# A change to a kernel

A Trainium2 kernel in Tile. Each change is traced through the code before it is run; then its result is given, and at the end why.

## The inputs

From the reference program:

~~~python
kernel_name = 'mk_flamingo_gated_d1_seqx_r4_4e5f4d'
~~~

The reference program's inputs, by name, type and shape:

~~~text
x: float32 [8, 256, 512]
ctx_2048: float32 [8, 256, 512]
mask_BxS2_bk0: bool [8, 256]
g_xattn: float32 [1]
g_ffn: float32 [1]
L0_ffn_w_router: float32 [8, 512]
L0_ffn_w_gate: float32 [8, 192, 512]
L0_ffn_w_up: float32 [8, 192, 512]
L0_ffn_w_down: float32 [8, 512, 192]
~~~

## The kernel

This version passes the check below.

~~~python
import math
from contextlib import ExitStack
import concourse.bass as bass
import concourse.tile as tile
from concourse import mybir
from concourse.masks import make_identity
from concourse._compat import with_exitstack
FP = mybir.dt.float32
I32 = mybir.dt.int32
U32 = mybir.dt.uint32
AF = mybir.ActivationFunctionType
ALU = mybir.AluOpType
AX = mybir.AxisListType
PSUM = bass.MemoryType.PSUM
DRAM = bass.MemoryType.DRAM
PE, DVE, ACT, POOL, SP = (getattr(mybir.EngineType, n) for n in ("PE", "DVE", "Activation", "Pool", "SP"))
P = 128
B, S, D, M = 8, 256, 512, 256
E, I = 8, 192
T = B * S
TT = S // P
NT = T // P
HC = D // P
MC = M // P
IH = I // 2
EJ = E + 1
NL = 2 * EJ
LT = T // P
NQ = NT + E - 1
Q2 = 32
NS = Q2 + NQ
CV = 64
NP = B // 2
N0 = NT + 3
EPS = 1e-5
SC = 1.0 / math.sqrt(D)
BIG = 1e30
@with_exitstack
def gated_xattn_moe(ctx: ExitStack, tc: tile.TileContext, x, xT, ctxn, ctxT, mask, maskT, g_x, g_f, wr, wgu, wd, out):
    nc = tc.nc
    const = ctx.enter_context(tc.tile_pool(name="const", bufs=1))
    wp = ctx.enter_context(tc.tile_pool(name="w", bufs=1))
    xp = ctx.enter_context(tc.tile_pool(name="x", bufs=NT))
    cp = ctx.enter_context(tc.tile_pool(name="ctx", bufs=3))
    wk = ctx.enter_context(tc.tile_pool(name="work", bufs=1))
    sm_ = ctx.enter_context(tc.tile_pool(name="small", bufs=4))
    rt = ctx.enter_context(tc.tile_pool(name="route", bufs=1))
    ps = ctx.enter_context(tc.tile_pool(name="ps", bufs=8, space=PSUM))
    dr = ctx.enter_context(tc.tile_pool(name="dr", bufs=1, space=DRAM))
    apart = []
    def make(pool, size, tag, bufs, shape, name):
        if not apart:
            return pool.tile(shape, FP, tag=tag, bufs=bufs, name=name)
        key = "bank" if tag == "ps" else name.split("_")[0]
        if key not in apart[0]:
            apart[0][key] = pool.tile([P, size], FP, tag=tag, bufs=bufs, name=name)
        n = math.prod(shape[1:])
        v = apart[0][key][0:shape[0], 0:n]
        return v if len(shape) == 2 else v.rearrange("p (a b) -> p a b", a=shape[1])
    def row(shape, name):
        return make(wk, 512, "row", 12, shape, name)
    def half(shape, name):
        return make(wk, 256, "half", 8, shape, name)
    def chunks(shape, name):
        return make(wk, 512, "xT", 4, shape, name)
    def bank(shape, name):
        return make(ps, 512, "ps", 8, shape, name)
    ident = const.tile([P, P], FP, name="ident")
    make_identity(nc, ident)
    ones = const.tile([P, P], FP, name="ones")
    nc.gpsimd.memset(ones, 1.0)
    halves = const.tile([P, 2], FP, name="halves")
    nc.gpsimd.memset(halves[:, 0:1], 0.5)
    nc.gpsimd.memset(halves[:, 1:2], -0.5)
    mhalf = halves[:, 1:2]
    warm = const.tile([P, 2], FP, name="warm")
    nc.scalar.activation(warm, halves, AF.Exp)
    slot = const.tile([P, CV], FP, name="slot")
    nc.gpsimd.iota(slot, pattern=[[1, CV]], base=0, channel_multiplier=0, allow_small_or_imprecise_dtypes=True)
    mval = const.tile([P, MC], FP, name="mval")
    nc.gpsimd.iota(mval, pattern=[[P, MC]], base=0, channel_multiplier=1, allow_small_or_imprecise_dtypes=True)
    mk0 = const.tile([P, B, MC], FP, name="mk0")
    nc.gpsimd.memset(mk0, 0.0)
    goff = const.tile([P, NP], FP, name="goff")
    for h in range(2):
        nc.gpsimd.iota(goff[h * CV:(h + 1) * CV, :], pattern=[[2 * M, NP]], base=h * M, channel_multiplier=0,
                       allow_small_or_imprecise_dtypes=True)
    below = const.tile([P, P], FP, name="below")
    nc.gpsimd.affine_select(out=below, in_=ones, pattern=[[1, P]], compare_op=ALU.is_gt, fill=0.0,
                            base=0, channel_multiplier=-1)
    rest = const.tile([P, P], FP, name="rest")
    nc.gpsimd.affine_select(out=rest, in_=ones, pattern=[[-1, P]], compare_op=ALU.is_ge, fill=0.0,
                            base=0, channel_multiplier=1)
    ecol = const.tile([P, 2, EJ], FP, name="ecol")
    nc.gpsimd.iota(ecol, pattern=[[0, 2], [1, EJ]], base=0, channel_multiplier=0, allow_small_or_imprecise_dtypes=True)
    lbase = const.tile([1, NL], FP, name="lbase")
    nc.gpsimd.iota(lbase, pattern=[[T, NL]], base=0, channel_multiplier=0, allow_small_or_imprecise_dtypes=True)
    ltile = const.tile([P, NL], FP, name="ltile")
    nc.gpsimd.iota(ltile, pattern=[[-LT, NL]], base=0, channel_multiplier=0, allow_small_or_imprecise_dtypes=True)
    nc.gpsimd.tensor_scalar(ltile[:, E:EJ], ltile[:, E:EJ], float(Q2), None, ALU.add)
    keep = const.tile([P, NL], FP, name="keep")
    nc.gpsimd.memset(keep, 1.0)
    nc.gpsimd.memset(keep[:, E:EJ], 0.0)
    qv = const.tile([P, 1], FP, name="qv")
    nc.gpsimd.iota(qv, pattern=[[0, 1]], base=0, channel_multiplier=1, allow_small_or_imprecise_dtypes=True)
    iw = const.tile([P, NT, 2, 4], FP, name="iw")
    nc.gpsimd.memset(iw, 0.0)
    nc.gpsimd.iota(iw[:, :, :, 0], pattern=[[P, NT], [0, 2]], base=0, channel_multiplier=1,
                   allow_small_or_imprecise_dtypes=True)
    none = const.tile([P, NL * LT, 4], FP, name="none")
    nc.gpsimd.memset(none, 0.0)
    nc.gpsimd.memset(none[:, :, 0:1], float(T))
    prs = [[const.tile([P, 2, CV], FP, name=f"pr_{h}_{t}") for t in range(TT)] for h in range(2)]
    for h in range(2):
        for t in range(TT):
            nc.gpsimd.memset(prs[h][t], 0.0)
    mk8 = const.tile([P, B, MC], maskT.dtype, name="mk8")
    nc.sync.dma_start(out=mk8, in_=maskT)
    xs = [xp.tile([P, D], FP, tag="xt", name=f"x_{i}") for i in range(NT)]
    xTs = []
    def load_batch(b):
        t = cp.tile([P, HC, S], FP, tag="xT", bufs=3, name=f"xT_{b}")
        nc.sync.dma_start(out=t, in_=xT[b])
        xTs.append(t)
        for i in range(b * TT, (b + 1) * TT):
            nc.sync.dma_start(out=xs[i], in_=x[i * P:(i + 1) * P, :])
    load_batch(0)
    gates = const.tile([P, 2], FP, name="gates")
    nc.sync.dma_start(out=gates[:, 0:1], in_=g_x.unsqueeze(0).broadcast_to([P, 1]))
    nc.sync.dma_start(out=gates[:, 1:2], in_=g_f.unsqueeze(0).broadcast_to([P, 1]))
    tg = const.tile([P, 2], FP, name="tg")
    hg = const.tile([P, 1], FP, name="hg")
    wr_sb = wp.tile([P, HC, E], FP, name="wr_sb")
    nc.sync.dma_start(out=wr_sb, in_=wr)
    load_batch(1)
    load_batch(2)
    GU, DN = HC * 2 * I, 2 * D
    wgu_sb = wp.tile([P, E * GU], FP, name="wgu_sb")
    wd_sb = wp.tile([IH, E * DN], FP, name="wd_sb")
    def load_expert(e):
        nc.sync.dma_start(out=wgu_sb[:, e * GU:(e + 1) * GU], in_=wgu[:, e * GU:(e + 1) * GU])
        nc.sync.dma_start(out=wd_sb[:, e * DN:(e + 1) * DN], in_=wd[:, e * DN:(e + 1) * DN])
    xn_d = dr.tile([T + 1, D], FP, name="xn_d")
    acc_d = dr.tile([T + 1, D], FP, name="acc_d")
    list_d = dr.tile([NL * T, 4], FP, name="list_d")
    mx = rt.tile([P, NT, 8], FP, name="mx")
    ix = rt.tile([P, NT, 8], U32, name="ix")
    rank = bank([P, NL], "rank")
    KEEP = {}
    spacer = const.tile([1, 1], FP, name="spacer")
    def stats(src, nm):
        st = sm_.tile([P, 6], FP, tag="st", name=f"st_{nm}")
        nc.vector.bn_stats(st, src)
        mv = sm_.tile([P, 2], FP, tag="mv", name=f"mv_{nm}")
        nc.vector.bn_aggr(mv, st)
        return mv
    def turned(src, nm):
        pt = bank([P, HC, P], f"pt_{nm}")
        for c in range(HC):
            nc.tensor.transpose(pt[:, c, :], src[:, c * P:(c + 1) * P], ident)
        dst = chunks([P, HC, P], f"xT_{nm}")
        nc.scalar.copy(dst, pt)
        return dst
    cnt = rt.tile([P, B], FP, name="cnt")
    vgt = rt.tile([P, B], FP, name="vgt")
    many = rt.tile([1, 1], I32, name="many")
    gid = rt.tile([P, NP], U32, name="gid")
    cns = [cp.tile([P, D], FP, name=f"cn_{p}", tag="cn", bufs=NP) for p in range(NP)]
    cTs = {}
    def m_find():
        mkf = rt.tile([P, B, MC], FP, name="mkf")
        nc.vector.tensor_copy(mkf, mk8)
        nc.vector.tensor_copy(mk0[:, :, 1], mkf[:, :, 0])
        pos = rt.tile([P, B, MC], FP, name="mpos")
        nc.vector.tensor_scalar(pos, mkf, -1000.0, 1000.0, ALU.mult, ALU.add)
        pm = bank([P, 2, B, MC], "pm")
        nc.tensor.matmul(pm[:, 0], lhsT=below, rhs=mkf, start=True, stop=False)
        nc.tensor.matmul(pm[:, 0], lhsT=ones, rhs=mk0, start=False, stop=True)
        nc.tensor.matmul(pm[:, 1], lhsT=ones, rhs=mkf, start=True, stop=True)
        nc.vector.tensor_tensor(pos, pos, pm[:, 0], ALU.add)
        pidx = bank([P, NP], "pidx")
        posv = pos.rearrange("p (n h) c -> p n c h", h=2)
        for p in range(NP):
            oh = sm_.tile([P, MC, 2, CV], FP, tag="oh", bufs=2, name=f"oh_{p}")
            nc.vector.tensor_tensor(oh, slot.unsqueeze(1).unsqueeze(1).broadcast_to([P, MC, 2, CV]),
                                    posv[:, p].unsqueeze(3).broadcast_to([P, MC, 2, CV]), ALU.is_equal)
            for c in range(MC):
                nc.tensor.matmul(pidx[:, p:p + 1], lhsT=oh[:, c].rearrange("p h v -> p (h v)"), rhs=mval[:, c:c + 1],
                                 start=(c == 0), stop=(c == MC - 1))
            nc.vector.tensor_tensor(gid[:, p:p + 1], pidx[:, p:p + 1], goff[:, p:p + 1], ALU.add)
            nc.gpsimd.indirect_dma_start(out=cns[p], out_offset=None, in_=ctxn.rearrange("b m d -> (b m) d"),
                                         in_offset=bass.IndirectOffsetOnAxis(ap=gid[:, p:p + 1], axis=0))
        nc.vector.tensor_reduce(cnt, pm[:, 1], AX.X, ALU.add)
        most = rt.tile([P, 1], FP, name="most")
        nc.vector.tensor_reduce(most, cnt, AX.X, ALU.max)
        nc.vector.tensor_copy(many, most[0:1, :])
        nc.vector.tensor_scalar(most, most, float(CV), None, ALU.is_le)
        nc.vector.tensor_scalar(vgt, cnt, 1.0, most, ALU.min, ALU.mult)
        nc.scalar.activation(tg, gates, AF.Tanh)
        nc.vector.tensor_scalar(hg, tg[:, 1:2], 0.5, None, ALU.mult)
        nc.vector.tensor_scalar(vgt, vgt, tg[:, 0:1], None, ALU.mult)
    def m_turn(p):
        mv = stats(cns[p], f"c{p}")
        nc.vector.tensor_scalar(mv[:, 0:1], mv[:, 0:1], -1.0, None, ALU.mult)
        g = row([P, D], f"cc_{p}")
        nc.scalar.activation(g, cns[p], AF.Identity, bias=mv[:, 0:1])
        pt = bank([P, HC, P], f"pt_c{p}")
        for c in range(HC):
            nc.tensor.transpose(pt[:, c, :], g[:, c * P:(c + 1) * P], ident)
        cTs[p] = cp.tile([P, HC, 2, CV], FP, name=f"cT_{p}", tag="cT", bufs=2)
        nc.scalar.copy(cTs[p].rearrange("p c h v -> p c (h v)"), pt)
    def m_hide(b):
        neg = sm_.tile([P, CV], FP, tag="neg", bufs=2, name=f"neg_{b}")
        nc.vector.tensor_scalar(neg, slot, cnt[:, b:b + 1], -BIG, ALU.is_ge, ALU.mult)
        KEEP["neg", b] = neg
    def long_way():
        cT = wgu_sb[:, 0:HC * M].rearrange("p (c m) -> p c m", c=HC)
        cn = wgu_sb[:, HC * M:HC * M + MC * D].rearrange("p (c d) -> p c d", c=MC)
        mk = rt.tile([P, M], mask.dtype, name="mk")
        one = {k: rt.tile([P, n], FP, name=k) for k, n in
               (("l_st", 6), ("l_mv", 2), ("l_rs", 1), ("l_vg", 1), ("l_nmx", 1), ("l_den", 1))}
        mv, rs, vg, nmx, den = (one[k] for k in ("l_mv", "l_rs", "l_vg", "l_nmx", "l_den"))
        for b in range(B):
            nc.gpsimd.dma_start(out=mk, in_=mask[b:b + 1, :].broadcast_to([P, M]))
            nc.gpsimd.dma_start(out=cT, in_=ctxT[b])
            nc.gpsimd.dma_start(out=cn, in_=ctxn[b].rearrange("(c p) d -> p c d", p=P))
            neg = half([P, M], "ln")
            nc.vector.tensor_scalar(neg, mk, -1.0, BIG, ALU.add, ALU.mult)
            nc.vector.tensor_reduce(vg, mk, AX.X, ALU.max)
            nc.vector.tensor_mul(vg, vg, tg[:, 0:1])
            for i in range(b * TT, (b + 1) * TT):
                nc.vector.bn_stats(one["l_st"], xs[i])
                nc.vector.bn_aggr(mv, one["l_st"])
                nc.vector.tensor_scalar(mv[:, 1:2], mv[:, 1:2], EPS, None, ALU.add)
                nc.gpsimd.tensor_tensor(rs, mv[:, 1:2], mhalf, ALU.pow)
                xa = row([P, D], "lx")
                nc.vector.tensor_scalar(xa, xs[i], mv[:, 0:1], rs, ALU.subtract, ALU.mult)
                xaT = turned(xa, "l")
                psc = bank([P, M], "psc_l")
                for c in range(HC):
                    nc.tensor.matmul(psc, lhsT=xaT[:, c, :], rhs=cT[:, c, :], start=(c == 0), stop=(c == HC - 1))
                sc = half([P, M], "ls")
                nc.vector.tensor_tensor_reduce(sc, psc, neg, -SC, BIG, ALU.add, ALU.min, nmx)
                pr = half([P, M], "lp")
                nc.scalar.activation(pr, sc, AF.Exp, bias=nmx, scale=-1.0, accum_out=den)
                nc.vector.reciprocal(den, den)
                nc.vector.tensor_mul(den, den, vg)
                ppt = bank([P, MC, P], "ppt_l")
                for c in range(MC):
                    nc.tensor.transpose(ppt[:, c, :], pr[:, c * P:(c + 1) * P], ident)
                prT = half([P, MC, P], "lt")
                nc.scalar.copy(prT, ppt)
                pav = bank([P, D], "pav_l")
                for c in range(MC):
                    nc.tensor.matmul(pav, lhsT=prT[:, c, :], rhs=cn[:, c, :], start=(c == 0), stop=(c == MC - 1))
                nc.vector.scalar_tensor_tensor(xs[i], pav, den, xs[i], ALU.mult, ALU.add)
    def a_stats(i):
        mv = stats(xs[i], f"a{i}")
        nc.vector.tensor_scalar(mv[:, 1:2], mv[:, 1:2], EPS, None, ALU.add)
        rs = sm_.tile([P, 1], FP, tag="rs", name=f"rs_{i}")
        nc.gpsimd.tensor_tensor(rs, mv[:, 1:2], mhalf, ALU.pow)
        KEEP["rs", i] = rs
    def a_scores(i):
        b, t = divmod(i, TT)
        p, h = divmod(b, 2)
        psc = bank([P, CV], f"psc_{i}")
        for c in range(HC):
            nc.tensor.matmul(psc, lhsT=xTs[b][:, c, t * P:(t + 1) * P], rhs=cTs[p][:, c, h, :],
                             start=(c == 0), stop=(c == HC - 1))
        sc = sm_.tile([P, CV], FP, tag="sc", bufs=2, name=f"sc_{i}")
        top = sm_.tile([P, 1], FP, tag="top", name=f"top_{i}")
        nc.vector.tensor_tensor_reduce(sc, psc, KEEP["neg", b], SC, -BIG, ALU.add, ALU.max, top)
        rs = KEEP.pop(("rs", i))
        nc.vector.scalar_tensor_tensor(top, top, -1.0, rs, ALU.mult, ALU.mult)
        den = sm_.tile([P, 1], FP, tag="den", name=f"den_{i}")
        nc.scalar.activation(prs[h][t][:, h, :], sc, AF.Exp, bias=top, scale=rs, accum_out=den)
        KEEP["den", i] = den
    def a_probs(i):
        b, t = divmod(i, TT)
        ppt = bank([P, P], f"ppt_{i}")
        nc.tensor.transpose(ppt, prs[b % 2][t].rearrange("p h v -> p (h v)"), ident)
        prT = half([P, P], f"prT_{i}")
        nc.scalar.copy(prT, ppt)
        r, den = sm_.tile([P, 1], FP, tag="r", name=f"r_{i}"), KEEP.pop(("den", i))
        nc.vector.reciprocal(r, den)
        nc.vector.tensor_mul(r, r, vgt[:, b:b + 1])
        KEEP["prT", i], KEEP["r", i] = prT, r
    def a_values(i):
        pav = bank([P, D], f"pav_{i}")
        nc.tensor.matmul(pav, lhsT=KEEP.pop(("prT", i)), rhs=cns[i // TT // 2], start=True, stop=True)
        total = sm_.tile([P, 1], FP, tag="total", name=f"total_{i}")
        nc.vector.scalar_tensor_tensor(xs[i], pav, KEEP.pop(("r", i)), xs[i], ALU.mult, ALU.add, accum_out=total)
        nm = iw[:, i, 0, 2:3]
        nc.vector.tensor_scalar(nm, total, -1.0 / D, None, ALU.mult)
        square = row([P, D], f"sq_{i}")
        ve = sm_.tile([P, 1], FP, tag="ve", name=f"ve_{i}")
        nc.scalar.activation(square, xs[i], AF.Square, bias=nm, accum_out=ve)
        KEEP["ve", i] = ve
    def f_scale(i):
        ve = KEEP.pop(("ve", i))
        nc.vector.tensor_scalar(ve, ve, 1.0 / D, EPS, ALU.mult, ALU.add)
        nc.gpsimd.tensor_tensor(iw[:, i, :, 3], ve.broadcast_to([P, 2]), halves, ALU.pow)
    def f_norm(i):
        rs = iw[:, i, 1, 3:4]
        nb = sm_.tile([P, 1], FP, tag="nb", name=f"nb_{i}")
        nc.vector.tensor_mul(nb, iw[:, i, 0, 2:3], rs)
        y = row([P, D], f"xf_{i}")
        nc.scalar.activation(y, xs[i], AF.Identity, bias=nb, scale=rs)
        nc.sync.dma_start(out=xn_d[i * P:(i + 1) * P, :], in_=y)
        KEEP["xf", i] = y
    def f_turn(i):
        KEEP["xfT", i] = turned(KEEP.pop(("xf", i)), f"f{i}")
    def f_logits(i):
        xT = KEEP.pop(("xfT", i))
        plg = bank([P, E], f"plg_{i}")
        for c in range(HC):
            nc.tensor.matmul(plg, lhsT=xT[:, c, :], rhs=wr_sb[:, c, :], start=(c == 0), stop=(c == HC - 1))
        KEEP["plg", i] = plg
    def f_choose(i):
        plg = KEEP.pop(("plg", i))
        nc.vector.max(mx[:, i, :], plg)
        nc.vector.max_index(ix[:, i, :], mx[:, i, :], plg)
        m = sm_.tile([P, 2, EJ], FP, tag="m", name=f"m_{i}")
        nc.vector.tensor_tensor(m, ecol, ix[:, i, 0:2].unsqueeze(2).broadcast_to([P, 2, EJ]), ALU.is_equal)
        KEEP["m", i] = m
        if i % TT == TT - 1:
            weights(i - TT + 1, i + 1)
    def weights(lo, hi):
        n = hi - lo
        d = sm_.tile([P, n], FP, tag="d", name=f"d_{lo}")
        nc.vector.tensor_sub(d, mx[:, lo:hi, 1], mx[:, lo:hi, 0])
        nc.scalar.activation(d, d, AF.Exp)
        o = sm_.tile([P, n], FP, tag="o", name=f"o_{lo}")
        nc.vector.tensor_scalar(o, d, 1.0, None, ALU.add)
        nc.vector.reciprocal(o, o)
        nc.vector.tensor_scalar(iw[:, lo:hi, 0, 1], o, hg, None, ALU.mult)
        nc.vector.tensor_mul(iw[:, lo:hi, 1, 1], d, iw[:, lo:hi, 0, 1])
    def f_rank(i):
        m = KEEP["m", i].rearrange("p k e -> p (k e)")
        nc.tensor.matmul(rank, lhsT=below, rhs=m, start=False, stop=True, skip_group_check=True)
        at = sm_.tile([P, 2, EJ], FP, tag="at", name=f"at_{i}")
        nc.vector.tensor_mul(at, KEEP["m", i], rank.rearrange("p (k e) -> p k e", k=2))
        pos = sm_.tile([P, 2], U32, tag="pos", name=f"pos_{i}")
        with nc.allow_low_precision(reason="whole numbers under 2 ** 16"):
            nc.vector.tensor_reduce(pos, at, AX.X, ALU.add)
        nc.tensor.matmul(rank, lhsT=rest, rhs=KEEP.pop(("m", i)).rearrange("p k e -> p (k e)"), start=False, stop=True, skip_group_check=True)
        KEEP["pos", i] = pos
    def f_list(i):
        pos = KEEP.pop(("pos", i))
        for k in range(2):
            free(nc.gpsimd.indirect_dma_start(
                out=list_d[:, :], out_offset=bass.IndirectOffsetOnAxis(ap=pos[:, k:k + 1], axis=0),
                in_=iw[:, i, k, :], in_offset=None), "list")
    def free(inst, group):
        nc.gpsimd.memset(spacer, 0.0)
        inst = inst.ins
        tc.declare_no_dep(inst, group=group, reason="other rows")
        tc.add_to_no_dep_group(group, inst)
    def on(f, i):
        if 0 <= i < NT:
            f(i)
    with tc.manual_schedule(engines={PE, DVE, ACT, POOL, SP}):
        m_find()
        a_stats(0)
        m_turn(0)
        v = nc.values_load(many[0:1, 0:1], engines=[PE, DVE, ACT, POOL, SP], min_val=0, max_val=M,
                           skip_runtime_bounds_check_because="rows of a memory")
        with tc.If(v > CV):
            apart.append({})
            long_way()
        apart.clear()
        nc.gpsimd.dma_start(out=list_d.rearrange("(p r) c -> p r c", p=P), in_=none)
        for d in (xn_d, acc_d):
            nc.gpsimd.dma_start(out=d[T:T + 1, :], in_=none[0:1].rearrange("p r c -> p (r c)")[:, 0:D])
        nc.tensor.matmul(rank, lhsT=ones[0:1, :], rhs=lbase, start=True, stop=True)
        m_hide(0)
        a_stats(1)
        for s in range(NT + 6):
            on(f_scale, s - 2)
            on(f_choose, s - 5)
            on(a_scores, s)
            on(a_probs, s - 1)
            on(f_rank, s - 5)
            on(f_norm, s - 2)
            on(a_values, s - 1)
            on(f_turn, s - 3)
            on(f_logits, s - 4)
            if (s - 5) % TT == TT - 1:
                for k in range(TT):
                    on(f_list, s - 5 - TT + 1 + k)
            on(a_stats, s + 2)
            if s % TT == TT - 1 and s + 1 < NT:
                m_hide((s + 1) // TT)
            if s % 4 == 2 and s // 4 + 1 < NP:
                m_turn(s // 4 + 1)
            if s % TT == 1 and s // TT + 3 < B:
                load_batch(s // TT + 3)
            if 2 <= s < 2 + E:
                load_expert(s - 2)
        u = rt.tile([P, NL], I32, name="u")
        nc.vector.tensor_scalar(u, rank, float(P - 1), None, ALU.add)
        nc.vector.tensor_scalar(u, u, 7, None, ALU.arith_shift_right)
        nti = rt.tile([P, NL], FP, name="nti")
        nc.vector.tensor_tensor(nti, u, ltile, ALU.add)
        end = rt.tile([P, NL], FP, name="end")
        nc.vector.tensor_tensor_scan(end, keep, nti, 0.0, ALU.mult, ALU.add)
        past = rt.tile([P, NL - 1], FP, name="past")
        nc.vector.tensor_scalar(past, end[:, 0:NL - 1], qv, None, ALU.is_le)
        j = rt.tile([P, 1], FP, name="j")
        nc.vector.tensor_reduce(j, past, AX.X, ALU.add)
        begin = rt.tile([P, 1], FP, name="begin")
        nc.vector.tensor_tensor_reduce(past, past, end[:, 0:NL - 1], 1.0, 0.0, ALU.mult, ALU.max, begin)
        at = rt.tile([P, 1], FP, name="at")
        nc.vector.tensor_scalar(at, j, float(LT), qv, ALU.mult, ALU.add)
        src = rt.tile([P, 1], U32, name="src")
        nc.vector.tensor_sub(src, at, begin)
        lists = rt.tile([NS, P, 4], FP, name="lists")
        nc.gpsimd.indirect_dma_start(out=lists.rearrange("q r c -> q (r c)"), out_offset=None,
                                     in_=list_d.rearrange("(q r) c -> q (r c)", r=P),
                                     in_offset=bass.IndirectOffsetOnAxis(ap=src[0:NS, :], axis=0))
        pj = bank([1, NS], "pj")
        nc.tensor.transpose(pj, j[0:NS, :], ident[0:NS, 0:NS])
        eqi = rt.tile([1, NS], I32, name="eqi")
        nc.vector.tensor_scalar(eqi[:, 0:Q2], pj[:, 0:Q2], float(E - 1), None, ALU.min)
        nc.vector.tensor_scalar(eqi[:, Q2:NS], pj[:, Q2:NS], float(EJ), float(E - 1), ALU.subtract, ALU.min)
        nt_i = rt.tile([1, 2], I32, name="nt_i")
        nc.vector.tensor_copy(nt_i[:, 0:1], end[0:1, E - 1:E])
        nc.vector.tensor_scalar(nt_i[:, 1:2], end[0:1, NL - 1:NL], float(Q2), None, ALU.subtract)
        pid = bank([P, 4, NS], "pid")
        for c in range(4):
            nc.tensor.transpose(pid[:, c, :], lists[:, :, c], ident[0:NS, 0:NS])
        ids = rt.tile([P, NS], U32, name="ids")
        nc.vector.tensor_copy(ids, pid[:, 0, :])
        wq = rt.tile([P, NS], FP, name="wq")
        nc.vector.tensor_copy(wq, pid[:, 1, :])
        mq = rt.tile([P, NQ], FP, name="mq")
        nc.vector.tensor_scalar(mq, pid[:, 2, 0:NQ], -1.0, None, ALU.mult)
        dq = rt.tile([P, NQ], FP, name="dq")
        nc.vector.tensor_copy(dq, pid[:, 3, 0:NQ])
    def gather(src, q, name):
        g = row([P, D], f"{name}_{q}")
        nc.gpsimd.indirect_dma_start(out=g, out_offset=None, in_=src[:, :],
                                     in_offset=bass.IndirectOffsetOnAxis(ap=ids[:, q:q + 1], axis=0))
        KEEP[name, q] = g
    def scatter(dst, q, z, group):
        free(nc.gpsimd.indirect_dma_start(out=dst, out_offset=bass.IndirectOffsetOnAxis(ap=ids[:, q:q + 1], axis=0),
                                          in_=z, in_offset=None, bounds_check=T - 1, oob_is_err=False), group)
    def turn(q):
        KEEP["xgT", q] = turned(KEEP["xg", q], f"g{q}")
    def gate_up(q):
        v = nc.values_load(eqi[0:1, q:q + 1], engines=[PE], min_val=0, max_val=E - 1,
                           skip_runtime_bounds_check_because="a count of comparisons, at most E - 1")
        KEEP["v", q] = v
        xgT = KEEP.pop(("xgT", q))
        pgu = bank([P, 2 * I], f"pgu_{q}")
        for c in range(HC):
            nc.tensor.matmul(pgu, lhsT=xgT[:, c, :], rhs=wgu_sb[:, bass.ds(v * GU + c * 2 * I, 2 * I)],
                             start=(c == 0), stop=(c == HC - 1))
        th = half([P, I], f"th_{q}")
        nc.scalar.activation(th, pgu[:, 0:I], AF.Tanh, scale=0.5)
        nc.vector.scalar_tensor_tensor(th, th, 1.0, pgu[:, 0:I], ALU.add, ALU.mult)
        h = half([P, I], f"h_{q}")
        nc.vector.tensor_mul(h, th, pgu[:, I:2 * I])
        KEEP["h", q] = h
    def flip(q):
        h = KEEP.pop(("h", q))
        pht = bank([IH, 2, P], f"pht_{q}")
        for k in range(2):
            nc.tensor.transpose(pht[:, k, :], h[:, k * IH:(k + 1) * IH], ident)
        hT = half([IH, 2, P], f"hT_{q}")
        nc.vector.tensor_copy(hT, pht)
        KEEP["hT", q] = hT
    def down(q):
        hT, v = KEEP.pop(("hT", q)), KEEP.pop(("v", q))
        py = bank([P, D], f"py_{q}")
        for k in range(2):
            nc.tensor.matmul(py, lhsT=hT[:, k, :], rhs=wd_sb[:, bass.ds(v * DN + k * D, D)],
                             start=(k == 0), stop=(k == 1))
        y, xg = row([P, D], f"y_{q}"), KEEP.pop(("xg", q))
        if q < Q2:
            nc.scalar.activation(y, py, AF.Identity, bias=mq[:, q:q + 1], scale=wq[:, q:q + 1])
            nc.vector.scalar_tensor_tensor(y, xg, dq[:, q:q + 1], y, ALU.mult, ALU.add)
            scatter(acc_d[:, :], q, y, "acc")
        else:
            nc.scalar.activation(y, py, AF.Copy, scale=wq[:, q:q + 1])
            KEEP["y", q] = y
    def add(q):
        y, a = KEEP.pop(("y", q)), KEEP.pop(("acc", q))
        nc.vector.tensor_add(y, y, a)
        scatter(out, q, y, "out")
    AHEAD, LAG = 4, 4
    def run(qs, side=None, after=None):
        n = len(qs)
        def at(f, s, *more):
            if 0 <= s < n:
                f(*more[:1], qs[s], *more[1:]) if more else f(qs[s])
        for s in range(min(AHEAD, n)):
            at(gather, s, xn_d, "xg")
        for s in range(min(2, n)):
            at(turn, s)
        for s in range(n + LAG):
            at(gather, s + AHEAD, xn_d, "xg")
            at(gate_up, s)
            at(flip, s - 1)
            at(turn, s + 2)
            at(down, s - 2)
            if side and s >= 2 and s - 2 < n and qs[s - 2] == after:
                side()
            if 0 <= s - 3 < n and qs[s - 3] >= Q2:
                at(gather, s - 3, acc_d, "acc")
            if 0 <= s - LAG < n and qs[s - LAG] >= Q2:
                at(add, s - LAG)
    def more_tiles(k):
        if N0 < NQ:
            v = nc.values_load(nt_i[0:1, k:k + 1], engines=[PE, DVE, ACT, POOL, SP], min_val=0, max_val=NQ,
                               skip_runtime_bounds_check_because="tiles that the lists fill")
            with tc.If(v > N0):
                apart.append({})
                for q in range(k * Q2 + N0, k * Q2 + NQ):
                    gather(xn_d, q, "xg")
                    if k:
                        gather(acc_d, q, "acc")
                    turn(q)
                    gate_up(q)
                    flip(q)
                    down(q)
                    if k:
                        add(q)
                apart.clear()
    with tc.manual_schedule(engines={PE, DVE, ACT, POOL, SP}):
        run([*range(N0), *range(Q2, Q2 + N0)], lambda: more_tiles(0), N0 - 1)
        more_tiles(1)
def kernel(x, ctx_2048, mask_BxS2_bk0, g_xattn, g_ffn, L0_ffn_w_router, L0_ffn_w_gate, L0_ffn_w_up, L0_ffn_w_down):
    import numpy as np
    import concourse.bacc as bacc
    from concourse.bass_utils import run_bass_kernel_spmd
    x, ctxn, mask, g_x, g_f, wr, wg, wu, wd = (np.asarray(a) for a in (
        x, ctx_2048, mask_BxS2_bk0, g_xattn, g_ffn, L0_ffn_w_router, L0_ffn_w_gate, L0_ffn_w_up, L0_ffn_w_down))
    c = np.ascontiguousarray
    wgu = np.concatenate([wg, wu], axis=1)
    arrays = {
        "x": c(x.reshape(T, D)),
        "xT": c(x.reshape(B, S, HC, P).transpose(0, 3, 2, 1)),
        "ctxn": c(ctxn),
        "ctxT": c(ctxn.reshape(B, M, HC, P).transpose(0, 3, 2, 1)),
        "mask": c(mask),
        "maskT": c(mask.reshape(B, MC, P).transpose(2, 0, 1)),
        "g_x": c(g_x),
        "g_f": c(g_f),
        "wr": c(wr.reshape(E, HC, P).transpose(2, 1, 0)),
        "wgu": c(wgu.reshape(E, 2 * I, HC, P).transpose(3, 0, 2, 1).reshape(P, E * HC * 2 * I)),
        "wd": c(wd.reshape(E, D, 2, IH).transpose(3, 0, 2, 1).reshape(IH, E * 2 * D)),
    }
    nc = bacc.Bacc("TRN2", target_bir_lowering=False, num_devices=1)
    args = [nc.dram_tensor(k, a.shape, mybir.dt.from_np(a.dtype), kind="ExternalInput").ap() for k, a in arrays.items()]
    args.append(nc.dram_tensor("out", (T, D), FP, kind="ExternalOutput").ap())
    with tile.TileContext(nc) as tc:
        gated_xattn_moe(tc, *args)
    r = run_bass_kernel_spmd(nc, [arrays], core_ids=[0])
    return r.results[0]["out"].reshape(B, S, D)
~~~

## The check

Each version is built for the chip and then run in the instruction-level simulator with its race detector on. The run must end, and the outputs must be finite and agree with the reference within bounds. A version can fail by a data race, a semaphore race, a deadlock, NaN or inf, wrong values, a read of memory that it has not written, or a refusal by the build. The simulator fills memory that was never written with NaN and refuses most reads of bytes that still belong to an earlier tile. Tile gives a tile its slot at its first write; tiles of one tag take their slots in the order in which the code first writes them, while other ready work may be reordered; a deadlock over slots is found when the kernel is built.

## Change 1, to the kernel above

~~~diff
--- before.py
+++ after.py
@@ -31,7 +31,7 @@
 NS = Q2 + NQ
 CV = 64
 NP = B // 2
-N0 = NT + 3
+N0 = NT + 1
 EPS = 1e-5
 SC = 1.0 / math.sqrt(D)
 BIG = 1e30
@@ -40,7 +40,7 @@
     nc = tc.nc
     const = ctx.enter_context(tc.tile_pool(name="const", bufs=1))
     wp = ctx.enter_context(tc.tile_pool(name="w", bufs=1))
-    xp = ctx.enter_context(tc.tile_pool(name="x", bufs=NT))
+    xp = ctx.enter_context(tc.tile_pool(name="x", bufs=1))
     cp = ctx.enter_context(tc.tile_pool(name="ctx", bufs=3))
     wk = ctx.enter_context(tc.tile_pool(name="work", bufs=1))
     sm_ = ctx.enter_context(tc.tile_pool(name="small", bufs=4))
@@ -116,14 +116,16 @@
             nc.gpsimd.memset(prs[h][t], 0.0)
     mk8 = const.tile([P, B, MC], maskT.dtype, name="mk8")
     nc.sync.dma_start(out=mk8, in_=maskT)
-    xs = [xp.tile([P, D], FP, tag="xt", name=f"x_{i}") for i in range(NT)]
+    xall = xp.tile([P, NT, D], FP, name="xall")
+    xs = [xall[:, i, :] for i in range(NT)]
     xTs = []
+    def load_x(lo, hi):
+        nc.sync.dma_start(out=xall[:, lo:hi, :], in_=x[lo * P:hi * P, :].rearrange("(i p) d -> p i d", p=P))
     def load_batch(b):
         t = cp.tile([P, HC, S], FP, tag="xT", bufs=3, name=f"xT_{b}")
         nc.sync.dma_start(out=t, in_=xT[b])
         xTs.append(t)
-        for i in range(b * TT, (b + 1) * TT):
-            nc.sync.dma_start(out=xs[i], in_=x[i * P:(i + 1) * P, :])
+    load_x(0, TT)
     load_batch(0)
     gates = const.tile([P, 2], FP, name="gates")
     nc.sync.dma_start(out=gates[:, 0:1], in_=g_x.unsqueeze(0).broadcast_to([P, 1]))
@@ -133,7 +135,10 @@
     wr_sb = wp.tile([P, HC, E], FP, name="wr_sb")
     nc.sync.dma_start(out=wr_sb, in_=wr)
     load_batch(1)
+    load_x(TT, 3 * TT)
     load_batch(2)
+    load_x(3 * TT, NT // 2 + TT)
+    load_x(NT // 2 + TT, NT)
     GU, DN = HC * 2 * I, 2 * D
     wgu_sb = wp.tile([P, E * GU], FP, name="wgu_sb")
     wd_sb = wp.tile([IH, E * DN], FP, name="wd_sb")
@@ -194,7 +199,7 @@
         most = rt.tile([P, 1], FP, name="most")
         nc.vector.tensor_reduce(most, cnt, AX.X, ALU.max)
         nc.vector.tensor_copy(many, most[0:1, :])
-        nc.vector.tensor_scalar(most, most, float(CV), None, ALU.is_le)
+        nc.vector.tensor_scalar(most, most, 20.0, None, ALU.is_le)
         nc.vector.tensor_scalar(vgt, cnt, 1.0, most, ALU.min, ALU.mult)
         nc.scalar.activation(tg, gates, AF.Tanh)
         nc.vector.tensor_scalar(hg, tg[:, 1:2], 0.5, None, ALU.mult)
@@ -365,7 +370,7 @@
         m_turn(0)
         v = nc.values_load(many[0:1, 0:1], engines=[PE, DVE, ACT, POOL, SP], min_val=0, max_val=M,
                            skip_runtime_bounds_check_because="rows of a memory")
-        with tc.If(v > CV):
+        with tc.If(v > 20):
             apart.append({})
             long_way()
         apart.clear()
~~~

### Trace

1. Hunks in order.
   - `N0` goes from 19 to 17 tiles per list in the main run.
   - Pool `x` gets `bufs=1`.
   - The 16 `xt` tiles become one `xall` [128, 16, 512], with `xs[i]` as views.
   - `load_x` loads row ranges on the SP queue, and `load_batch` loses its x loads.
   - Four `load_x` calls are placed among the first loads.
   - The threshold for `most` becomes 20.0, and the `tc.If` threshold becomes 20.

2. Constants: T=2048, NT=16, TT=2, NQ=16+8-1=23, Q2=32, NS=55, N0=17. The main run covers q 0..16 and 32..48, and the `more_tiles` loops cover 17..22 and 49..54. No q in 0..22 or 32..54 is left out, provided the `If` is taken whenever a list fills more than 17 tiles. `tc.If(v > N0)` uses the same name, so the two agree.

3. Are any x rows left unloaded? The calls give [0,2), [2,6), [6,10) and [10,16): `3 * TT` is 6 and `NT // 2 + TT` is 10. Together they cover 0..15 once each. The source view `(i p) d -> p i d` puts row i*128+p at partition p, block i, which is what the old slices gave. Runs are 2 KiB, and the largest call has 128*6=768 of them, 48 per engine plus the completion entry, far below the descriptor limit that the Trainium skill gives for SP. Space is 16*2048 = 32 KiB per partition either way.

4. Can the one-tile form cause a slot wait? `xall` is one allocation in its own pool, first written by `load_x(0, TT)`, and nothing rotates through it. Its reads and writes are tracked on the tile, so DVE's `bn_stats(xs[i])` waits for the DMA. Treating slices as overlapping would only add waits that point backwards in program order, with no cycle. `load_batch(3)` at s=1 now refills only `xT`, after `a_scores(0)` and `a_scores(1)` have been issued. Closed.

5. Does the lower threshold leave the gate and branch inconsistent? `many` is the integer copy of the maximum count, and `most` is that maximum tested `<= 20.0`. The branch tests `v > 20`. Counts are whole numbers, so exactly one path has weight: at 20 or fewer `vgt` is the gate, above it `vgt` is 0 and `long_way` runs. The mask's density is not printed, so both must work.

6. Does `long_way` read x before it is loaded? It walks `b` 0..7 and reads `xs[0]` to `xs[15]`. Before the change only batches 0..2 were loaded ahead of the branch; batches 3..7 came from `load_batch` in the loop and would have overwritten the result. Now all four `load_x` calls precede the branch and no later line reloads x. This suspicion closes through the moved calls themselves.

7. Long path arithmetic. `neg` is (mk-1)*1e30: 0 for kept, -1e30 for masked. `sc` = -SC*(psc+neg), `nmx` = its minimum, so Exp with scale -1 and bias nmx gives exp(s - max), with finite masked terms that go to 0. `den` becomes vg/den. Subtracting x's mean matches centring the context rows in `m_turn`, since (x-mean)·c equals x·(c-mean). Values use raw context rows in both paths. A fully masked batch has vg=0, as `vgt` has through `min(cnt, 1)`.

8. Then the short path still runs over the updated xs. `a_stats(0)` read the old `xs[0]`, while later stats read new rows; this only changes `rs`, which is finite and positive. For a batch with at least one kept row, `prs` is at most 1 with one element at 1, `den` is at least about 1, and gathered rows are in range because unmatched slots give `goff`. There `r` = 1/den * 0 = 0, so `a_values` adds zero to xs and computes its sums from the long result. Nothing turns NaN there.

9. Tiles in the branch. With `apart` active, half keys are `ln`, `ls`, `lp`, `lt` (4 of 8), row key `lx`, chunk key `xT`, and one PSUM bank for `pt_l`, `psc_l`, `ppt_l`, `pav_l`. Each reuse of that bank is a tracked write after a read: ACT copies `pt` before PE writes `psc`, DVE reduces `psc` before the transposes. Every group opens with `start=True`. `cT` and `cn` take wgu_sb columns 0..1023 and 1024..2047. `load_expert(0)` (0..1535) and `load_expert(1)` overwrite them later, from s=2, ordered after the reads on the same tile.

10. N0=17 inside `run`: n=34. The side call fires when `qs[s-2] == 16`, so s=18, after `down(16)`. Live there: xg for positions 17..22 (6 rows), chunks for 19 and 20, `h_33` and `hT_32`. The branch adds `xg` and `y` rows (8 of 12), one chunk (3 of 4), three halves (5 of 8) and one bank. The relative position equals that with 19, so slots fit. The first acc gather comes at s=20 for q=32, after the branch has scattered 17..22 into `acc_d`. Last trip s=37: `add` of position 33, q=48.

11. The branches now matter for ordinary routing: the tile count lies in 16..23. In the loop, q=18's gather overwrites the shared xg only after `down(17)` read it. Its `y` write by ACT waits for the scatter, because `declare_no_dep` concerns only members of the scatter group. `mq`, `dq` have 23 columns, so q=22 is legal; `ids`, `wq`, `eqi` have 55, so q=54 is legal. Padded tiles carry id T, whose row is zeroed in both DRAM tiles and whose scatter is dropped by `bounds_check=T - 1`.

12. For k=1, `gather(acc_d, q)` follows every acc scatter, including those in the first branch, and reads a tracked tile; only scatter pairs were exempted. Each token's row in `out` comes from its second-choice tile once. `values_load` on PE runs six times per branch, each value popped by `down`.

13. Forecast: no fault is found. The riskiest new access is `long_way` reading and updating all of `xs` if the mask exceeds 20; `load_x(NT // 2 + TT, NT)` ahead of the branch, with no reload later, closes it. Remaining doubt sits in branch bodies that may not have executed before.

Verdict before the run: it passes the check (chance of passing: 86 in 100).

### Result

The version passed the check.

## Why change 1 passed

A near version read memory that it had not written, or went out of bounds:

~~~text
RuntimeError: Attempt to read data for sbuf tensor x_6_140 (id: 34) accessed memory that's uninitialized
~~~

From that version to this one:

~~~diff
--- before.py
+++ after.py
@@ -41,5 +41,5 @@
     const = ctx.enter_context(tc.tile_pool(name="const", bufs=1))
     wp = ctx.enter_context(tc.tile_pool(name="w", bufs=1))
-    xp = ctx.enter_context(tc.tile_pool(name="x", bufs=NT))
+    xp = ctx.enter_context(tc.tile_pool(name="x", bufs=1))
     cp = ctx.enter_context(tc.tile_pool(name="ctx", bufs=3))
     wk = ctx.enter_context(tc.tile_pool(name="work", bufs=1))
@@ -117,12 +117,14 @@
     mk8 = const.tile([P, B, MC], maskT.dtype, name="mk8")
     nc.sync.dma_start(out=mk8, in_=maskT)
-    xs = [xp.tile([P, D], FP, tag="xt", name=f"x_{i}") for i in range(NT)]
+    xall = xp.tile([P, NT, D], FP, name="xall")
+    xs = [xall[:, i, :] for i in range(NT)]
     xTs = []
+    def load_x(lo, hi):
+        nc.sync.dma_start(out=xall[:, lo:hi, :], in_=x[lo * P:hi * P, :].rearrange("(i p) d -> p i d", p=P))
     def load_batch(b):
         t = cp.tile([P, HC, S], FP, tag="xT", bufs=3, name=f"xT_{b}")
         nc.sync.dma_start(out=t, in_=xT[b])
         xTs.append(t)
-        for i in range(b * TT, (b + 1) * TT):
-            nc.sync.dma_start(out=xs[i], in_=x[i * P:(i + 1) * P, :])
+    load_x(0, TT)
     load_batch(0)
     gates = const.tile([P, 2], FP, name="gates")
@@ -134,5 +136,8 @@
     nc.sync.dma_start(out=wr_sb, in_=wr)
     load_batch(1)
+    load_x(TT, 3 * TT)
     load_batch(2)
+    load_x(3 * TT, NT // 2 + TT)
+    load_x(NT // 2 + TT, NT)
     GU, DN = HC * 2 * I, 2 * D
     wgu_sb = wp.tile([P, E * GU], FP, name="wgu_sb")
~~~

The version holds because all of x is loaded before the branch that now runs. `with tc.If(v > 20)` calls `long_way()`, whose loop reads `xs[0]` to `xs[15]` through `nc.vector.bn_stats(one["l_st"], xs[i])`. The calls `load_x(0, TT)`, `load_x(TT, 3 * TT)`, `load_x(3 * TT, NT // 2 + TT)` and `load_x(NT // 2 + TT, NT)` fill blocks 0-1, 2-5, 6-9 and 10-15 earlier in the code, and nothing reloads x afterwards.

In the near version only `load_batch(0)` to `load_batch(2)` come first, filling tiles 0 to 5. `load_batch(3)`, at s=1 of the later loop, is the first load of tile 6, and the message names `x_6_140`. The main loop does not read tile 6 until `a_stats(6)` at s=4, so the early reader is `long_way`. The two versions differ only in the x tile and its loads, so the input has a batch with more than 20 kept rows.

The original kernel has the same late loads. What most likely protected it is `v > CV`, false for counts up to 64.

The rule, a read needs an earlier write of those bytes, comes from the stated check and the message. Both thresholds are 20, so one path alone has weight.

On a chip. No chip run of this version is shown, and a pass in the simulator leaves that open.

The trace in hindsight. Step 6 decided it: only batches 0..2 were loaded before the branch in the old code, and the moved loads close that. One clause of step 11 is false: row T is not zeroed in `xn_d` and `acc_d`. It is copied from `none`, where `nc.gpsimd.memset(none[:, :, 0:1], float(T))` puts 2048.0 in every fourth element. This does no harm, since the row is finite and written, and scatters with id T are dropped by `bounds_check=T - 1`. Recounted and right: 768 runs and 48 per engine, `wgu_sb` columns 0..1535 for expert 0, n=34, the side call at s=18, the last `add` at s=37 for q=48. Step 5 left the mask density open; the near message settles that the long path is taken. The doubt in step 13 about unexecuted bodies is thereby settled for `long_way`; for the bodies of `more_tiles` no printed run shows whether they were entered.

To carry over. When a change lowers the threshold of a runtime branch, list every buffer the newly reachable body reads and check that each load stands before the branch or, in the body, before the read, and that no later load overwrites what the body wrote and later code still needs.
